# A change to a kernel

A Trainium2 kernel in raw Bass. Each change is traced through the code before it is run; then its result is given, and at the end why.

## The inputs

From the reference program:

~~~python
kernel_name = 'mk_audio_tower_d1_tok_audfeat512_r4_549df8'
~~~

The reference program's inputs, by name, type and shape:

~~~text
x: float32 [32, 1024, 48]
L0_tok_chan_w: float32 [64, 8]
L0_tok_chan_b: float32 [64, 8]
L0_tok_conv_w: float32 [128, 512, 8]
L0_tok_marker: float32 [128]
L0_attn_qkv_w: float32 [384, 128]
L0_attn_qkv_b: float32 [384]
L0_attn_out_w: float32 [128, 128]
L0_attn_out_b: float32 [128]
L0_ffn_Wg: float32 [128, 8]
L0_ffn_bg: float32 [8]
L0_ffn_W1: float32 [8, 128, 128]
L0_ffn_b1: float32 [8, 128]
L0_ffn_W2: float32 [8, 128, 128]
L0_ffn_b2: float32 [8, 128]
~~~

## The kernel

This version passes the check below. Parts that the changes do not touch are left out, as marked.

~~~python
from contextlib import ExitStack
import numpy as np
import concourse.bass as bass
from concourse import mybir
ALU = mybir.AluOpType
ACT = mybir.ActivationFunctionType
F32 = mybir.dt.float32
F32R = mybir.dt.float32r
I32 = mybir.dt.int32
AX = mybir.AxisListType
P = 128
BATCH, T_RAW, CHANS = 32, 1024, 48
PATCH, PER_CHAN, MAX_CHANS = 8, 8, 64
TOKENS = T_RAW // PATCH
HID = 128
HEADS, HD = 8, 16
EXPERTS = 8
KCH = PATCH * CHANS // P
GB = 4
GROUPS = BATCH // GB
GT = GB * TOKENS
TILES = BATCH + 1
MT = BATCH
EPS = 1e-5
SCALE = HD ** -0.5
XSLOTS = 4
EARLY = 5
COLS = {}
def _columns():
    at = 0
# ... lines 31 to 35 left out
        COLS[name] = (at, n)
        at += n
    return at
NCOLS = _columns()
def audio_tower_kernel(nc, xt, convw, consts, wqkv, wo, w1, w2, b2bd, out):
# ... lines 41 to 43 left out
    with ctx:
# ... lines 45 to 48 left out
        cst = sb("cst", [P, NCOLS])
        def const(name):
            at, n = COLS[name]
            return cst[:, at:at + n]
        conv_sb = sb("conv_sb", [P, KCH, PER_CHAN, HID])
        weff = sb("weff", [P, KCH, HID])
        cbw = sb("cbw", [P, KCH, HID])
        ones = sb("ones", [P, P])
        pe_bias = sb("pe_bias", [P, HID])
        x_sb = sb("x_sb", [P, XSLOTS, KCH, GT])
        h = sb("h", [P, TILES, HID])
        stats = sb("stats", [P, TILES, 6])
# ... lines 61 to 63 left out
        wqkv_sb = sb("wqkv_sb", [P, 5, HID])
        wo_sb = sb("wo_sb", [P, HID])
        ident_r = sb("ident_r", [P, P], F32R)
        ones_head = sb("ones_head", [P, 2, 32])
        xn = sb("xn", [P, 2, GB, HID])
        xnT = sb("xnT", [P, 2, GT])
        xnT_m = sb("xnT_m", [P, 1])
# ... lines 71 to 81 left out
        negm = [sb(f"negm{s}", [P, P], F32R) for s in range(2)]
# ... lines 83 to 91 left out
        km_pad = sb("km_pad", [P, P])
# ... lines 93 to 95 left out
        km_stack = sb("km_stack", [P, HEADS // 2, P], F32R)
        qm_shift = sb("qm_shift", [P, 2 * 120 + HEADS])
        vm_heads, bv_wide = cbw[:, 0, :], cbw[:, 1, :]
# ... lines 99 to 106 left out
        w1_sb = conv_flat[:, 0:EXPERTS * HID].rearrange("p (e n) -> p e n", e=EXPERTS)
        w2_sb = conv_flat[:, EXPERTS * HID:2 * EXPERTS * HID].rearrange("p (e n) -> p e n", e=EXPERTS)
        b2_sb = conv_flat[:, 2 * EXPERTS * HID:(2 * EXPERTS + GB) * HID].rearrange("p (b n) -> p b n", b=GB)
# ... lines 110 to 117 left out
        at = TILES * P
# ... lines 119 to 124 left out
        wgrpT = sb("wgrpT", [P, P])
        banks = ctx.enter_context(nc.psum_tensor("banks", [P, 8, 512], F32))
        def bank(n, k=1):
            return banks[:, n:n + k, :].rearrange("p a b -> p (a b)")
        consts_in = sem("consts_in")
        conv_in = sem("conv_in")
        weights_in = sem("weights_in")
        ffn_in = sem("ffn_in")
        x_in = [sem(f"x_in{s}") for s in range(XSLOTS)]
# ... lines 134 to 143 left out
        bias_sum = sem("bias_sum")
        setup_xn = sem("setup_xn")
        stats_done = sem("stats_done")
# ... lines 147 to 149 left out
        pe_bias_done = sem("pe_bias_done")
        weff_done = sem("weff_done")
        tok_done = sem("tok_done")
        h_done = sem("h_done")
# ... lines 154 to 156 left out
        xn_done = sem("xn_done")
        ready = {k: sem(f"{k}_ready") for k in ("xnT", "q", "qp", "k", "kp", "v", "smk", "out")}
        taken = {k: sem(f"{k}_taken") for k in ("xnT", "q", "qp", "k", "kp", "v", "smk", "out")}
        setup_ready = sem("setup_ready")
        setup_taken = sem("setup_taken")
        marker_set = sem("marker_set")
# ... lines 163 to 206 left out
        def groups(eng, step):
            step(0, 0)
            with eng.Fori(1, GROUPS - 4, 2) as g:
# ... lines 210 to 213 left out
        def between(steps, g, e):
            if isinstance(g, int) and g < 3 and e % 3 == 1:
# ... lines 216 to 218 left out
        def ffn_groups(eng, experts):
            for g in range(3):
                experts(g)
            with eng.Fori(3, GROUPS - 1, 1) as g:
                experts(g)
            experts(GROUPS - 1)
            experts(GROUPS, BATCH)
        def part(n):
            return slice(0, EARLY * GB) if n == 0 else slice(EARLY * GB, TILES)
        @block.sync
        def _(sp):
            sp.dma_start(cst[:, :], consts).then_inc(consts_in, 16)
            sp.dma_start(conv_sb[:, :, :, :], convw).then_inc(conv_in, 16)
            for g in range(XSLOTS):
# ... lines 233 to 245 stand in the diff
                    dst = parts_dram[bass.ds(g, 1), which].rearrange("g h a d n -> g a h d n")[0, part]
                    sp.dma_start(dst, split[:, 2 * which + part, :].bitcast(F32)).then_inc(parts_out[which], 16)
            def stack_q(g, s):
                for e in range(2):
                    for j in range(4):
                        row = P // 2 * e + HD * j
                        src = parts_dram[bass.ds(g, 1), 0].rearrange(
                            "g (r e) a d n -> g e a d r n", e=2)[0, e, j // 2]
                        dst = q_stack[s][row:row + HD, e:HEADS:2, :, :].rearrange("p r b t -> p r (b t)")
                        sp.dma_start(dst.bitcast(F32), src).then_inc(q_stacked[s], 16)
            def stack_k(g, s):
                for e in range(2):
                    src = parts_dram[bass.ds(g, 1), 1].rearrange("g (r e) a d n -> g e (a d) r n", e=2)[0, e]
                    for j in range(2):
                        row = P // 2 * e + 2 * HD * j
                        dst = k_stack[s][row:row + 2 * HD, :, :, :].rearrange("p r b t -> p r (b t)")
                        sp.dma_start(dst.bitcast(F32), src).then_inc(k_stacked[s], 16)
            def hold(signal, value):
                sp.wait_ge(signal, value)
                if not isinstance(value, int):
                    sp.sem_inc(sp_held, 1)
            def put_both(g):
                hold(q_split, g + 1)
                put(0, g)
                hold(k_split, g + 1)
                put(1, g)
            def stack_both(g, s, late):
                if late:
                    hold(scored, (g - 1) * GB)
                hold(parts_out[0], (g + 1) * 32)
                stack_q(g, s)
                hold(parts_out[1], (g + 1) * 32)
                stack_k(g, s)
# ... lines 279 to 285 stand in the diff
                    row = P // 2 * e + HD * j
                    sp.dma_start(km_rows[row:row + HD, :],
                                 km_dram.rearrange("(r e) d -> e d r", e=2)[e],
# ... lines 289 to 294 stand in the diff
                put_both(g + 1)
            with sp.Fori(2, GROUPS - 3, 2) as g:
                ahead(g, 0)
                ahead(g + 1, 1)
            ahead(GROUPS - 2, 0)
            stack_both(GROUPS - 1, 1, True)
            def store(g):
                sp.wait_ge(y_taken, (g + 1) * EXPERTS)
                sp.dma_start(out[bass.ds(g * GB, GB), 1:TOKENS + 1, :].rearrange("b t c -> t b c"),
                             h[:, bass.ds(g * GB, GB), :]).then_inc(stored, 16)
            with sp.Fori(0, GROUPS, 1) as g:
                store(g)
            sp.wait_ge(y_taken, (GROUPS + 1) * EXPERTS)
            sp.dma_start(out[:, 0, :], h[0:BATCH, MT, :]).then_inc(stored, 16)
            sp.wait_ge(stored, 16 * (GROUPS + 1))
        @block.gpsimd
        def _(pool):
            def hold(signal, value):
                pool.wait_ge(signal, value)
                if not isinstance(value, int):
# ... lines 315 to 317 left out
            def stage_a(g, s, first):
                hold(xn_done, g + 1)
                if first:
                    pool.wait_ge(marker_set, 1)
                pool.tensor_tensor(h[:, bass.ds(g * GB, GB), :], h[:, bass.ds(g * GB, GB), :],
                                   obias[:, :].rearrange("p (a n) -> p a n", a=1).to_broadcast([P, GB, HID]),
                                   ALU.add).then_inc(h_biased, 1)
                for which, halves in ((0, ("q", "qp")), (1, ("k", "kp"))):
                    x32 = q32[:, :, :] if which == 0 else k_all[:, bass.ds(g * GB, GB), :]
# ... lines 327 to 329 left out
                    hold(taken[halves[0]], g + 1)
                    hold(taken[halves[1]], g + 1)
                    if which == 0 and (not isinstance(g, int) or g >= 1):
                        hold(ready["smk"], g)
                    pool.tensor_tensor(x32, rope_a[:, which], rope_b[:, which],
                                       ALU.add).then_inc(rope_summed, 1)
                    hold(rope_summed, 2 * g + which + 1)
                    if not isinstance(g, int) or g >= 1:
# ... lines 338 to 343 left out
            def keep_v(g, s):
                hold(taken["v"], g + 1)
                pool.tensor_copy(v_all[:, bass.ds(g * GB, GB), :], v_fix[:, s]).then_inc(v_kept, 1)
# ... lines 347 to 352 left out
            def keep(g, s):
                hold(x2t_taken, g + 1)
                pool.tensor_copy(x2T[:, bass.ds(g * GT, GT)], xnT[:, s, :]).then_inc(x2_kept, 1)
            def regroup(g):
                if not isinstance(g, int) or g >= 1:
                    hold(wT_ready, g)
                pool.tensor_copy(wgrp[:, :].rearrange("p (b e) -> p b e", b=GB),
                                 gate[:, bass.ds(g * GB, GB), :]).then_inc(wgrp_done, 1)
# ... lines 361 to 372 left out
            pool.tensor_copy(x2T[:, GROUPS * GT:], xnT[:, 0, 0:P]).then_inc(x2_kept, 1)
# ... lines 374 to 378 left out
        def _(act):
            act.wait_ge(consts_in, 16)
            nc.scalar.copy(ident_r[:, :], const("ident")).then_inc(ident_r_done, 1)
            def take_x2(g):
# ... lines 383 to 387 left out
                nc.scalar.copy(xnT[:, s, :], bank(6)).then_inc(x2t_taken, 1)
            def take_xnT(g, s):
                act.wait_ge(ready["xnT"], g + 1)
                nc.scalar.copy(xnT[:, s, :], bank(6)).then_inc(taken["xnT"], 1)
            def take_v(g, s):
                act.wait_ge(ready["v"], g + 1)
                if not isinstance(g, int) or g >= 2:
                    act.wait_ge(v_kept, g - 1)
                nc.scalar.copy(v_fix[:, s], bank(7).rearrange("p (b n) -> p b n", b=GB)).then_inc(taken["v"], 1)
            def take_smk(g):
                act.wait_ge(ready["smk"], g + 1)
                nc.scalar.copy(smk_sb[:, bass.ds(g * GB, GB), :], bank(7).rearrange("p (b n) -> p b n", b=GB)[:, :, 0:HEADS]
                               ).then_inc(taken["smk"], 1)
            def exps(n, b, late):
# ... lines 402 to 408 left out
                at, _ = COLS["hide_high"]
# ... lines 410 to 442 left out
            def take_last_x2():
# ... lines 444 to 446 left out
                nc.scalar.copy(xnT[:, 0, 0:P], bank(6)[:, 0:P]).then_inc(x2t_taken, 1)
# ... lines 448 to 451 left out
            def gelu(n, e, cols, late):
# ... lines 453 to 455 left out
                else:
                    act.wait_ge(pv_done, BATCH)
                at, _ = COLS["b1"]
                nc.scalar.activation(hid[:, e % 2, 0:cols], bank(e % 2)[:, 0:cols], ACT.Gelu,
                                     bias=cst[:, at + e:at + e + 1]).then_inc(gelu_done, 1)
            def experts(g, cols=GT):
                static = isinstance(g, int)
                rows = GB * EXPERTS if cols == GT else EXPERTS
                for e in range(EXPERTS):
                    gelu(g * EXPERTS + e, e, cols, not static or g >= 1 or e >= 2)
                    if e == 1:
                        act.wait_ge(wT_ready, g + 1)
                        if not static or g >= 1:
                            act.wait_ge(b2_ready, g)
                        nc.scalar.copy(wgrpT[0:rows, 0:min(cols, P)],
                                       bank(5)[0:rows, 0:min(cols, P)]).then_inc(wT_taken, 1)
                    between(BETWEEN, g, e)
            ffn_groups(act, experts)
        @block.vector
        def _(dve):
            v = nc.vector
            links = [0]
            def link(ins):
# ... lines 479 to 533 stand in the diff
                t = [ln_tmp[:, c, 0:n] for c in range(5)]
                y = rstd[:, tiles]
                v.tensor_tensor(t[0], me, mo, ALU.add)
                v.tensor_tensor(t[1], me, mo, ALU.subtract)
                link(v.tensor_tensor(t[2], se, so, ALU.add))
                link(v.tensor_tensor(t[3], t[1], t[1], ALU.mult))
                link(v.scalar_tensor_tensor(out=t[1], in0=t[3], scalar=float(HID) / 4, in1=t[2],
                                            op0=ALU.mult, op1=ALU.add))
                link(v.tensor_scalar(t[4], t[1], 1.0 / HID, EPS, ALU.mult, ALU.add))
                link(v.tensor_scalar(y.bitcast(I32), t[4].bitcast(I32), -0.5, float(0x5f3759df),
                                     ALU.mult, ALU.add))
                for _ in range(3):
                    link(v.tensor_tensor(t[1], y, y, ALU.mult))
                    link(v.scalar_tensor_tensor(out=t[2], in0=t[1], scalar=-0.5, in1=t[4],
                                                op0=ALU.mult, op1=ALU.mult))
                    link(v.scalar_tensor_tensor(out=y, in0=t[2], scalar=1.5, in1=y,
# ... lines 550 to 565 stand in the diff
            v.tensor_tensor(qm[:, 1:2], bank(3)[:, 1:2], cst[:, bias_at + 2:bias_at + 3],
                            ALU.add).then_inc(km_set, 1)
            dve.wait_ge(km_set, 1)
            v.tensor_scalar(km_pad[:, :].rearrange("p (a n) -> p a n", a=4)[:, :, 0:HEADS],
                            const("headmask").rearrange("p (a h) -> p a h", a=1).to_broadcast([P, 4, HEADS]),
                            qm[:, 1:2], None, ALU.mult)
            v.tensor_scalar(qm_shift[:, 120:120 + HEADS], const("headmask"), qm[:, 0:1], None, ALU.mult)
            v.tensor_scalar(qm_tiled[:, :, :],
                            const("headmask").rearrange("p (a h) -> p a h", a=1).to_broadcast([P, 16, HEADS]),
                            qm[:, 0:1], None, ALU.mult)
            v.tensor_copy(vm_row[:, :], bank(3)[0:1, 128:256])
            at, _ = COLS["low_key"]
            low_key = cst[:, at:at + 1]
            link(v.tensor_tensor(vm_heads[:, :], bank(3)[:, 128:256], const("headrows"), ALU.mult))
            v.scalar_tensor_tensor(out=one_parts[:, :], in0=const("headrows"), scalar=low_key,
                                   in1=const("headrows"), op0=ALU.mult, op1=ALU.subtract)
            link(v.tensor_scalar(vm_hid[:, :], vm_heads[:, :], low_key, None, ALU.mult))
            v.tensor_tensor(vm_parts[:, :], vm_hid[:, :], vm_heads[:, :], ALU.subtract)
            at, _ = COLS["parity"]
            for e in range(2):
                v.tensor_scalar(wo_head[:, e, :], wo_sb[:, :], cst[:, at + e:at + e + 1], None, ALU.mult)
# ... lines 587 to 598 stand in the diff
                table = const("cos" if c % 2 == 0 else "sin")
                dst = (rope_a if c % 2 == 0 else rope_b)[:, c // 2]
                dve.wait_ge(ready[name], g + 1)
                if not isinstance(g, int) or g >= 1:
                    dve.wait_ge(rope_summed, 2 * g - 1 + c // 2)
                v.scalar_tensor_tensor(out=dst, in0=bank(bank_of).rearrange("p (b t) -> p b t", b=GB),
                                       scalar=cst[:, bias_at + c:bias_at + c + 1],
                                       in1=table.rearrange("p (a t) -> p a t", a=1).to_broadcast([P, GB, TOKENS]),
                                       op0=ALU.add, op1=ALU.mult).then_inc(taken[name], 1)
            def negmax_of(n, b, s, smk_ready, late):
                dve.wait_ge(max_scored, n + 1)
                v.tensor_reduce(negmax[:, b % 2, :], bank(0, 2).rearrange("p (h t) -> p h t", h=HEADS),
                                AX.X, ALU.max, negate=True).then_inc(row_max, 1)
                dve.wait_ge(row_max, n + 1)
                if smk_ready is not None:
                    dve.wait_ge(taken["smk"], smk_ready)
                if late:
                    dve.wait_ge(scored, n - 1)
                wide = [t.rearrange("p (a h) -> p a h", a=1).to_broadcast([P, 4, HEADS])
                        for t in (smk_sb[:, bass.ds(n, 1), :].rearrange("p a h -> p (a h)"),
                                  negmax[:, b % 2, :])]
                v.scalar_tensor_tensor(out=negm[b % 2][:, :].rearrange("p (a n) -> p a n", a=4)[:, :, 0:HEADS],
                                       in0=wide[0], scalar=-1.0, in1=wide[1], op0=ALU.mult, op1=ALU.min
# ... lines 622 to 626 left out
            def norm(n, b, s):
# ... lines 628 to 631 left out
                v.tensor_tensor(attT[:, s, b], od[:, 0:256].rearrange("p (e t) -> p e t", e=2),
                                rec[:, b % 2:b % 2 + 1, :].to_broadcast([P, 2, TOKENS]),
                                ALU.mult).then_inc(norm_done, 1)
            def take_out(g):
                dve.wait_ge(ready["out"], g + 1)
                dve.wait_ge(h_biased, g + 1)
                v.tensor_tensor(grp(h, g), bank(6).rearrange("p (b n) -> p b n", b=GB), grp(h, g),
                                ALU.add).then_inc(taken["out"], 1)
                dve.wait_ge(taken["out"], g + 2)
                for b in range(GB):
                    ins = v.bn_stats(stats[:, bass.ds(g * GB + b, 1), :].rearrange("p a n -> p (a n)"),
                                     h[:, bass.ds(g * GB + b, 1), :].rearrange("p a n -> p (a n)"))
                ins.then_inc(stats_done, 1)
            def stack_km():
                dve.wait_ge(km_in, 8 * 16)
                low, _ = COLS["low_row"]
                at, _ = COLS["row_parity"]
                link(v.tensor_scalar(km_hid[:, :], km_rows[:, :], cst[:, low:low + 1], None, ALU.mult))
                link(v.tensor_tensor(km_parts[:, :], km_rows[:, :], km_hid[:, :], ALU.subtract))
                for r in range(HEADS // 2):
                    ins = v.tensor_scalar(
                        km_stack[:, r, :].rearrange("p (a n) -> p a n", a=4)[:, :, 2 * r:2 * r + 2],
# ... lines 654 to 666 stand in the diff
            def x2(g):
                s = g % 2
                if g >= 2:
                    dve.wait_ge(x2t_ready, g - 1)
                else:
                    dve.wait_ge(ready["xnT"], GROUPS)
                for b in range(GB):
                    ins = normalize(xn[:, s, b, :], g * GB + b)
                ins.then_inc(x2n_done, 1)
            def take_logits(g, n=GB):
                dve.wait_ge(logits_ready, g + 1)
                v.tensor_tensor(logits[:, g * GB:g * GB + n, :],
                                bank(7)[:, 0:n * P].rearrange("p (b e) -> p b e", b=n)[:, :, 0:EXPERTS],
                                const("bg").rearrange("p (a e) -> p a e", a=1).to_broadcast([P, n, EXPERTS]),
                                ALU.add).then_inc(logits_taken, 1)
            def wide(t):
                n = t.shape[-1]
                return t.rearrange("p (n a) -> p n a", a=1).to_broadcast([P, n, EXPERTS])
            def best(scores, top, pick, tmp, t):
                n = t.stop - t.start
                rank = const("rank").rearrange("p (a e) -> p a e", a=1).to_broadcast([P, n, EXPERTS])
                link(v.tensor_reduce(top, scores, AX.X, ALU.max))
                link(v.tensor_tensor(tmp, scores, wide(top), ALU.is_equal))
                link(v.tensor_tensor(tmp, tmp, rank, ALU.mult))
                link(v.tensor_reduce(gs[:, 7, t], tmp, AX.X, ALU.max))
                link(v.tensor_tensor(pick, tmp, wide(gs[:, 7, t]), ALU.is_equal))
            def gates_up_to_gap(n):
# ... lines 694 to 696 left out
                link(v.scalar_tensor_tensor(out=gt[:, 3, t], in0=gt[:, 0, t], scalar=-3.0e38,
                                            in1=logits[:, t, :], op0=ALU.mult, op1=ALU.add))
                best(gt[:, 3, t], gs[:, 1, t], gt[:, 1, t], gt[:, 2, t], t)
                v.tensor_tensor(gs[:, 2, t], gs[:, 1, t], gs[:, 0, t], ALU.subtract).then_inc(gap_done, 1)
            def gates_from_gap(n):
                t = part(n)
                dve.wait_ge(gap_exp, n + 1)
                link(v.tensor_scalar(gs[:, 4, t], gs[:, 3, t], 1.0, None, ALU.add))
                link(v.reciprocal(gs[:, 5, t], gs[:, 4, t]))
                link(v.tensor_tensor(gs[:, 6, t], gs[:, 5, t], gs[:, 3, t], ALU.mult))
                v.tensor_tensor(gt[:, 2, t], gt[:, 0, t], wide(gs[:, 5, t]), ALU.mult)
                link(v.tensor_tensor(gt[:, 3, t], gt[:, 1, t], wide(gs[:, 6, t]), ALU.mult))
                v.tensor_tensor(gate[:, t, :], gt[:, 2, t], gt[:, 3, t], ALU.add).then_inc(gate_done, 1)
                dve.wait_ge(gate_done, n + 1)
            def dve_step(g, s):
# ... lines 712 to 722 left out
                if static and g == GROUPS - 2:
                    dve.wait_ge(stats_done, GROUPS + g - 1)
# ... lines 725 to 727 left out
                if last:
                    dve.wait_ge(stats_done, GROUPS + g - 1)
# ... lines 730 to 768 left out
            for half in range(2):
                link(v.tensor_reduce(mq[:, half, 0:1], bank(7)[:, 256 * half:256 * half + P + 1], AX.X, ALU.max))
                v.tensor_scalar(mq[:, half, 1:2], mq[:, half, 0:1], -SCALE, None,
                                ALU.mult).then_inc(mq_max, 1)
            gates_from_gap(0)
            def last_scales():
                dve.wait_ge(stats_done, 2 * GROUPS)
                layernorm_scales((GROUPS - 2) * GB, 2 * GB)
                x2(6)
            def marker_norm():
                for half in range(2):
                    dve.wait_ge(mq_exp, half + 1)
                    link(v.reciprocal(mq[:, half, 3:4], mq[:, half, 2:3]))
                    v.tensor_scalar(pmq[:, half, :], pmq[:, half, :], mq[:, half, 3:4], None,
                                    ALU.mult).then_inc(mq_norm, 1)
# ... lines 784 to 788 left out
            def marker_heads():
                dve.wait_ge(mq_step, 4)
                link(v.tensor_tensor(mq_sel[:, :, :],
                                     bank(7)[:, 0:BATCH * HEADS].rearrange("p (b h) -> p b h", b=BATCH),
                                     const("headmask").rearrange("p (a h) -> p a h", a=1)
                                     .to_broadcast([P, BATCH, HEADS]), ALU.mult))
                v.tensor_reduce(attT_m[:, :], mq_sel[:, :, :], AX.X, ALU.add).then_inc(mq_att, 1)
            def marker_residual():
                dve.wait_ge(mq_step, 5)
                link(v.tensor_tensor(h[0:BATCH, MT, :], bank(6)[0:BATCH, 0:HID], h[0:BATCH, MT, :], ALU.add))
                link(v.bn_stats(stats[:, MT, :], h[:, MT, :]))
                layernorm_scales(MT, 1)
                dve.wait_ge(x2t_ready, GROUPS - 1)
                normalize(xn[:, 0, 0, :], MT).then_inc(x2n_done, 1)
# ... lines 803 to 807 left out
            def add_y(m, e, g, tiles, rows):
                dve.wait_ge(y_ready, m + 1)
                for b in range(tiles):
                    t = h[0:rows, bass.ds(g * GB + b, 1), :].rearrange("p a n -> p (a n)")
                    w = gate[0:rows, bass.ds(g * GB + b, 1), e]
                    ins = v.scalar_tensor_tensor(out=t, in0=bank(2 + e % 2)[0:rows, b * P:b * P + P],
                                                 scalar=w, in1=t, op0=ALU.mult, op1=ALU.add)
                ins.then_inc(y_taken, 1)
                dve.wait_ge(y_taken, m + 1)
            def add_experts(g, cols=GT):
                tiles, rows = (GB, P) if cols == GT else (1, BATCH)
                for e in range(EXPERTS):
                    add_y(g * EXPERTS + e, e, g, tiles, rows)
                    between(BETWEEN, g, e)
                    if e == 3:
                        dve.wait_ge(b2_ready, g + 1)
                        t = h[0:rows, bass.ds(g * GB, tiles), :]
                        v.tensor_tensor(t, bank(4)[0:rows, 0:tiles * P].rearrange("p (b n) -> p b n", b=tiles),
                                        t, ALU.add).then_inc(b2_taken, 1)
                        dve.wait_ge(b2_taken, g + 1)
            ffn_groups(dve, add_experts)
        @block.tensor
        def _(pe):
# ... lines 831 to 841 stand in the diff
                for b in range(GB):
                    for j in range(KCH):
# ... lines 844 to 861 stand in the diff
                    pe.wait_ge(taken["kp"], g)
                if not isinstance(g, int) or g >= 3:
                    pe.wait_ge(taken["out"], g - 2)
                for b in range(GB):
                    ins = nc.tensor.transpose(bank(6)[:, b * P:(b + 1) * P], xn[:, s, b, :], ident)
                ins.then_inc(ready["xnT"], 1)
            def project(name, g, s):
                if name in ("q", "qp"):
                    pe.wait_ge(taken["xnT"], g + 1)
                if name == "q" and (not isinstance(g, int) or g >= 1):
                    pe.wait_ge(taken["v"], g)
                if name in ("k", "kp"):
                    pe.wait_ge(taken[{"k": "q", "kp": "qp"}[name]], g + 1)
                c = ("q", "qp", "k", "kp").index(name)
                mm(bank(7 if c % 2 == 0 else 6), wqkv_sb[:, c, :], xnT[:, s, :], start=True,
                   stop=True).then_inc(ready[name], 1)
            def project_v(g, s):
                pe.wait_ge(taken["smk"], g + 1)
                for b in range(GB):
                    ins = mm(bank(7)[:, b * P:(b + 1) * P], xnT[:, s, b * P:(b + 1) * P], wqkv_sb[:, 4, :],
                             start=True, stop=True)
                ins.then_inc(ready["v"], 1)
            def marker_scores(g):
                pe.wait_ge(taken["k"], g + 1)
                pe.wait_ge(q_split, g + 1)
                for b in range(GB):
                    ins = mm(bank(7)[:, b * P:(b + 1) * P], q32[:, b, :], km_pad[:, :],
                             start=True, stop=True)
                ins.then_inc(ready["smk"], 1)
            def project_out(g, s, x2_before=0):
                pe.wait_ge(norm_done, (g + 1) * GB)
                if isinstance(g, int) and g == GROUPS - 1:
                    pe.wait_ge(taken["out"], g + 1)
                elif x2_before:
                    pe.wait_ge(x2t_taken, x2_before)
                else:
                    pe.wait_ge(taken["kp"], g + 4)
                for b in range(GB):
                    for e in range(2):
                        ins = mm(bank(6)[:, b * P:(b + 1) * P], attT[:, s, b, e, :], wo_head[:, e, :],
                                 start=(e == 0), stop=(e == 1))
                ins.then_inc(ready["out"], 1)
# ... lines 904 to 913 left out
            def score(n, b, s):
# ... lines 915 to 918 left out
                for r in range(HEADS // 2):
                    at = r % 2 * 2 * P
# ... lines 921 to 934 left out
            def weigh(n, b, s):
# ... lines 936 to 938 left out
                mm(od[:, 0:256].rearrange("p (e t) -> p e t", e=2), vm_parts[:, :],
                   pmk_parts[:, b % 2:b % 2 + 1, :].to_broadcast([P, 2, TOKENS]), start=True, stop=False)
                for r in range(HEADS // 2):
                    mm(od[32 * r:32 * r + 32, 0:256], v_fix[:, s, b, 32 * r:32 * r + 32],
                       probs[:, b % 2, 2 * r:2 * r + 2, :].rearrange("p e t -> p (e t)"),
                       start=False, stop=True)
                mm(od[:, 256:384], one_parts[:, :], pmk_parts[:, b % 2, :], start=True, stop=False)
                for e in range(2):
                    for r in range(HEADS // 2):
                        ins = mm(od[32 * r:32 * r + 32, 256:384], ones_head[:, e, :],
                                 probs[:, b % 2, 2 * r + e, :], start=False, stop=(e == 1))
                ins.then_inc(pv_done, 1)
            def x2(g, before=None, count=None):
# ... lines 952 to 957 left out
                for b in range(GB):
                    ins = nc.tensor.transpose(bank(6)[:, b * P:(b + 1) * P], xn[:, s, b, :], ident)
                ins.then_inc(x2t_ready, 1)
            wg_at, _ = COLS["wg"]
            def gate_logits(g, before=None, tiles=GB):
                s = g % 2
                pe.wait_ge(x2t_taken, g + 1)
                if g == 0:
                    pe.wait_ge(taken["v"], GROUPS)
                else:
                    pe.wait_ge(logits_taken, g)
                if before is not None:
                    pe.wait_ge(*before)
                for b in range(tiles):
                    ins = mm(bank(7)[:, b * P:(b + 1) * P], xnT[:, s, b * P:(b + 1) * P],
                             cst[:, wg_at:wg_at + P], start=True, stop=True)
                ins.then_inc(logits_ready, 1)
            def landed(g, s):
                if isinstance(g, int):
                    return 16 * NQ * (g // 2 + 1), 16 * NK * (g // 2 + 1)
# ... lines 978 to 990 stand in the diff
            def step(g, s):
                static = isinstance(g, int)
                first = static and g == 0
                ahead = not (static and g + 2 >= GROUPS)
                last = static and g == GROUPS - 1
                n = g * GB
                score(n, 0, s)
                if not first:
                    weigh(n - 1, GB - 1, 1 - s)
                score_max(n + 2, 2, s, None)
                if ahead:
                    transposes(g + 2, s)
                if not last:
                    project_v(g + 1, 1 - s)
                else:
                    x2(2, taken["out"], g)
# ... lines 1007 to 1009 left out
                if ahead:
                    project("q", g + 2, s)
                    project("qp", g + 2, s)
                elif not last:
                    x2(0, taken["out"], g)
# ... lines 1015 to 1021 left out
                if ahead:
                    project("k", g + 2, s)
                    project("kp", g + 2, s)
# ... lines 1025 to 1044 left out
            for half in range(2):
                at = 256 * half
# ... lines 1047 to 1070 left out
            def marker_out():
                pe.wait_ge(mq_att, 1)
                mm(bank(6)[0:BATCH, 0:HID], attT_m[:, :], wo_sb[:, :], start=True, stop=True).then_inc(mq_step, 1)
            def last_x2():
                pe.wait_ge(x2n_done, GROUPS + 1)
                nc.tensor.transpose(bank(6)[:, 0:P], xn[:, 0, 0, :], ident).then_inc(x2t_ready, 1)
# ... lines 1077 to 1081 left out
            pe.wait_ge(ffn_in, 48)
# ... lines 1083 to 1095 left out
            def gates_up(g, tiles, rows, late):
# ... lines 1097 to 1101 left out
                idn = ident if tiles == GB else cst[0:BATCH, COLS["ident"][0]:COLS["ident"][0] + BATCH]
                mm(bank(5)[0:tiles * EXPERTS, 0:rows], src, idn, start=True, stop=True).then_inc(wT_ready, 1)
# ... lines 1104 to 1131 left out
def kernel(**inputs):
# ... lines 1133 to 1173 left out
    b2bd = np.zeros((P, GB, HID), f)
# ... lines 1175 to 1189 left out
~~~

## The check

Each version is built for the chip and then run in the instruction-level simulator with its race detector on. The run must end, and the outputs must be finite and agree with the reference within bounds. A version can fail by a data race, a semaphore race, a deadlock, NaN or inf, wrong values, a read of memory that it has not written, or a refusal by the build. The simulator fills memory that was never written with NaN and refuses most reads of bytes that still belong to an earlier tile. The race detector takes semaphore waits and drains, with what follows from them, as order. Queue order serves between TensorE's matmuls and transposes, except in the row-tile case below; on another engine it does not order a compute instruction's write after an earlier compute instruction's read, whatever the distance. It also counts as data races, when nothing orders them, two engines on one PSUM bank and 32-partition quadrant, reads included; two matmuls from different row tiles of one tiling mode into one bank and quadrant; and two Pool instructions in which different Q7 cores both read or both write the same 16 partitions, the cores being counted from each operand's start partition. A wait on an engine's compute instruction covers its earlier compute instructions. Most reads of SBUF or PSUM bytes last written under another tensor's name are refused, padding included.

## Change 1, to the kernel above

~~~diff
--- before.py
+++ after.py
@@ -233,13 +233,11 @@
                 sp.dma_start(x_sb[:, g, :, :], xt[g]).then_inc(x_in[g], 16)
             sp.dma_start(wqkv_sb[:, :, :], wqkv).then_inc(weights_in, 16)
             sp.dma_start(wo_sb[:, :], wo).then_inc(weights_in, 16)
-            for g in range(XSLOTS, GROUPS):
+            def x_again(g):
                 sp.wait_ge(tok_done, g - XSLOTS + 1)
                 sp.dma_start(x_sb[:, g - XSLOTS, :, :], xt[g]).then_inc(x_in[g - XSLOTS], 16)
-            sp.wait_ge(weff_done, 2)
-            sp.dma_start(w1_sb[:, :, :], w1).then_inc(ffn_in, 16)
-            sp.dma_start(w2_sb[:, :, :], w2).then_inc(ffn_in, 16)
-            sp.dma_start(b2_sb[:, :, :], b2bd).then_inc(ffn_in, 16)
+            x_again(XSLOTS)
+            x_again(XSLOTS + 1)
             sp.wait_ge(pool_memsets, 2)
             def put(which, g):
                 for part in range(2):
@@ -279,7 +277,9 @@
             sp.wait_ge(km_set, 1)
             sp.dma_start(km_dram, qm[:, 1:2]).then_inc(km_out, 16)
             put_both(0)
+            x_again(XSLOTS + 2)
             stack_both(0, 0, False)
+            x_again(XSLOTS + 3)
             sp.wait_ge(km_out, 16)
             for e in range(2):
                 for j in range(4):
@@ -289,6 +289,10 @@
                                  allow_slow_non_contiguous=True).then_inc(km_in, 16)
             put_both(1)
             stack_both(1, 1, False)
+            sp.wait_ge(weff_done, 2)
+            sp.dma_start(w1_sb[:, :, :], w1).then_inc(ffn_in, 16)
+            sp.dma_start(w2_sb[:, :, :], w2).then_inc(ffn_in, 16)
+            sp.dma_start(b2_sb[:, :, :], b2bd).then_inc(ffn_in, 16)
             put_both(2)
             def ahead(g, s):
                 stack_both(g, s, True)
@@ -479,55 +483,6 @@
                 links[0] += 1
                 ins.then_inc(dve_chain, 1)
                 dve.wait_ge(dve_chain, links[0])
-            v.memset(ones[:, :], 1.0).then_inc(h_done, 1)
-            v.memset(km_pad[:, :], 0.0).then_inc(taken["out"], 1)
-            v.memset(qm_shift[:, :], 0.0).then_inc(h_done, 1)
-            v.memset(wgrpT[:, :], 0.0)
-            v.memset(km_stack[:, :, :].bitcast(F32), 0.0)
-            for s in range(2):
-                v.memset(negm[s][:, :].bitcast(F32), 0.0)
-            link(v.memset(ones_head[:, :, :], 0.0))
-            for e in range(2):
-                v.memset(ones_head[:, e, HD * e:HD * e + HD], 1.0)
-            v.memset(h[:, MT, :], 0.0).then_inc(memsets_done, 1)
-            dve.wait_ge(memsets_done, 1)
-            dve.wait_ge(consts_in, 16)
-            dve.wait_ge(conv_in, 16)
-            for table, acc in (("cb", cbw), ("cw", weff)):
-                at, _ = COLS[table]
-                for d in range(PER_CHAN):
-                    for j in range(KCH):
-                        c = at + j * PER_CHAN + d
-                        w = cst[:, c:c + 1]
-                        if d == 0:
-                            ins = v.tensor_scalar(acc[:, j, :], conv_sb[:, j, d, :], w, None, ALU.mult)
-                        else:
-                            ins = v.scalar_tensor_tensor(out=acc[:, j, :], in0=conv_sb[:, j, d, :], scalar=w,
-                                                         in1=acc[:, j, :], op0=ALU.mult, op1=ALU.add)
-                    if d < PER_CHAN - 1:
-                        link(ins)
-                ins.then_inc(weff_done, 1)
-            dve.wait_ge(bias_sum, 1)
-            v.tensor_tensor(pe_bias[:, :], bank(2)[:, 0:HID], const("pe"), ALU.add).then_inc(pe_bias_done, 1)
-            dve.wait_ge(pe_bias_done, 1)
-            at, _ = COLS["marker"]
-            link(v.tensor_copy(h[0:BATCH, MT, :], cst[0:BATCH, at:at + HID]))
-            link(v.bn_stats(stats[:, MT, :], h[:, MT, :]))
-            def grp(t, g):
-                return t[:, bass.ds(g * GB, GB), :]
-            def tok(g, s):
-                dve.wait_ge(tok_done, g + 1)
-                v.tensor_tensor(grp(h, g), bank(s).rearrange("p (b n) -> p b n", b=GB),
-                                pe_bias[:, :].rearrange("p (a n) -> p a n", a=1).to_broadcast([P, GB, HID]),
-                                ALU.add).then_inc(h_done, 1)
-                dve.wait_ge(h_done, g + 3)
-                for b in range(GB):
-                    ins = v.bn_stats(stats[:, bass.ds(g * GB + b, 1), :].rearrange("p a n -> p (a n)"),
-                               h[:, bass.ds(g * GB + b, 1), :].rearrange("p a n -> p (a n)"))
-                ins.then_inc(stats_done, 1)
-            with dve.Fori(0, GROUPS - 1, 2) as g:
-                tok(g, 0)
-                tok(g + 1, 1)
             def layernorm_scales(first, n):
                 tiles = bass.ds(first, n)
                 me, se, mo, so = (stats[:, tiles, c] for c in (1, 2, 4, 5))
@@ -550,16 +505,73 @@
                                                 op0=ALU.add, op1=ALU.mult))
                 link(v.scalar_tensor_tensor(out=shift[:, tiles], in0=t[0], scalar=-0.5, in1=y,
                                             op0=ALU.mult, op1=ALU.mult))
-            dve.wait_ge(stats_done, GROUPS)
-            layernorm_scales(0, TILES)
             def normalize(dst, n):
                 return v.tensor_scalar(dst, h[:, bass.ds(n, 1), :].rearrange("p a n -> p (a n)"),
                                        rstd[:, bass.ds(n, 1)], shift[:, bass.ds(n, 1)], ALU.mult, ALU.add)
+            v.memset(ones[:, :], 1.0).then_inc(h_done, 1)
+            v.memset(km_pad[:, :], 0.0).then_inc(taken["out"], 1)
+            v.memset(qm_shift[:, :], 0.0).then_inc(h_done, 1)
+            v.memset(wgrpT[:, :], 0.0)
+            v.memset(km_stack[:, :, :].bitcast(F32), 0.0)
+            for s in range(2):
+                v.memset(negm[s][:, :].bitcast(F32), 0.0)
+            link(v.memset(ones_head[:, :, :], 0.0))
+            for e in range(2):
+                v.memset(ones_head[:, e, HD * e:HD * e + HD], 1.0)
+            v.memset(h[:, MT, :], 0.0).then_inc(memsets_done, 1)
+            dve.wait_ge(memsets_done, 1)
+            dve.wait_ge(consts_in, 16)
+            at, _ = COLS["marker"]
+            link(v.tensor_copy(h[0:BATCH, MT, :], cst[0:BATCH, at:at + HID]))
+            link(v.bn_stats(stats[:, MT, :], h[:, MT, :]))
+            layernorm_scales(MT, 1)
             normalize(xn[:, 1, 0, :], MT).then_inc(setup_xn, 1)
+            dve.wait_ge(conv_in, 16)
+            for table, acc in (("cw", weff), ("cb", cbw)):
+                at, _ = COLS[table]
+                for d in range(PER_CHAN):
+                    for j in range(KCH):
+                        c = at + j * PER_CHAN + d
+                        w = cst[:, c:c + 1]
+                        if d == 0:
+                            ins = v.tensor_scalar(acc[:, j, :], conv_sb[:, j, d, :], w, None, ALU.mult)
+                        else:
+                            ins = v.scalar_tensor_tensor(out=acc[:, j, :], in0=conv_sb[:, j, d, :], scalar=w,
+                                                         in1=acc[:, j, :], op0=ALU.mult, op1=ALU.add)
+                    if d < PER_CHAN - 1:
+                        link(ins)
+                ins.then_inc(weff_done, 1)
+            dve.wait_ge(bias_sum, 1)
+            v.tensor_tensor(pe_bias[:, :], bank(2)[:, 0:HID], const("pe"), ALU.add).then_inc(pe_bias_done, 1)
+            dve.wait_ge(pe_bias_done, 1)
+            def grp(t, g):
+                return t[:, bass.ds(g * GB, GB), :]
+            def make_xn(g, s):
+                if not isinstance(g, int) or g >= 2:
+                    dve.wait_ge(ready["xnT"], g - 1)
+                for b in range(GB):
+                    ins = normalize(xn[:, s, b, :], g * GB + b)
+                ins.then_inc(xn_done, 1)
+            def tok(g, s):
+                dve.wait_ge(tok_done, g + 1)
+                v.tensor_tensor(grp(h, g), bank(s).rearrange("p (b n) -> p b n", b=GB),
+                                pe_bias[:, :].rearrange("p (a n) -> p a n", a=1).to_broadcast([P, GB, HID]),
+                                ALU.add).then_inc(h_done, 1)
+                dve.wait_ge(h_done, g + 3)
+                for b in range(GB):
+                    ins = v.bn_stats(stats[:, bass.ds(g * GB + b, 1), :].rearrange("p a n -> p (a n)"),
+                               h[:, bass.ds(g * GB + b, 1), :].rearrange("p a n -> p (a n)"))
+                ins.then_inc(stats_done, 1)
+            tok(0, 0)
+            tok(1, 1)
+            dve.wait_ge(stats_done, 2)
+            layernorm_scales(0, 2 * GB)
+            make_xn(0, 0)
+            make_xn(1, 1)
             dve.wait_ge(setup_ready, 1)
             v.tensor_copy(xnT_m[:, :], bank(3)[:, 0:1]).then_inc(setup_taken, 1)
             bias_at, _ = COLS["bias"]
-            v.tensor_scalar(bv_wide[:, :], ones[:, :], cst[:, bias_at + 4:bias_at + 5], None,
+            v.tensor_scalar(bv_wide, ones[:, :], cst[:, bias_at + 4:bias_at + 5], None,
                             ALU.mult).then_inc(setup_taken, 1)
             dve.wait_ge(setup_ready, 2)
             v.tensor_tensor(qm[:, 0:1], bank(3)[:, 0:1], cst[:, bias_at:bias_at + 1], ALU.add)
@@ -587,12 +599,6 @@
             v.tensor_tensor(obias[:, :], bank(3)[:, 256:384], const("ob"), ALU.add).then_inc(marker_set, 1)
             dve.wait_ge(marker_set, 1)
             v.tensor_tensor(h[0:BATCH, MT, :], h[0:BATCH, MT, :], obias[0:BATCH, :], ALU.add)
-            def make_xn(g, s):
-                if not isinstance(g, int) or g >= 2:
-                    dve.wait_ge(ready["xnT"], g - 1)
-                for b in range(GB):
-                    ins = normalize(xn[:, s, b, :], g * GB + b)
-                ins.then_inc(xn_done, 1)
             def take(name, g):
                 c = ("q", "qp", "k", "kp").index(name)
                 bank_of = {"q": 7, "qp": 6, "k": 7, "kp": 6}[name]
@@ -654,13 +660,23 @@
                         cst[:, at:at + 2].rearrange("p (a e) -> p a e", a=1).to_broadcast([P, 4, 2]),
                         km_parts[:, r:r + 1].bitcast(F32), None, ALU.mult)
                 ins.then_inc(km_stacked, 1)
-            make_xn(0, 0)
-            make_xn(1, 1)
-            for name in ("q", "qp", "k", "kp"):
-                take(name, 0)
+            tok(2, 0)
+            take("q", 0)
+            take("qp", 0)
+            tok(3, 1)
+            take("k", 0)
+            take("kp", 0)
+            tok(4, 0)
+            tok(5, 1)
+            take("q", 1)
+            take("qp", 1)
+            tok(6, 0)
+            take("k", 1)
+            take("kp", 1)
+            tok(7, 1)
+            dve.wait_ge(stats_done, GROUPS)
+            layernorm_scales(2 * GB, BATCH - 2 * GB)
             make_xn(2, 0)
-            for name in ("q", "qp", "k", "kp"):
-                take(name, 1)
             stack_km()
             negmax_of(0, 0, 0, 1, False)
             negmax_of(1, 1, 0, None, False)
@@ -831,11 +847,10 @@
             mm = nc.tensor.matmul
             pe.wait_ge(memsets_done, 1)
             pe.wait_ge(consts_in, 16)
+            ident = const("ident")
+            pe.wait_ge(setup_xn, 1)
+            nc.tensor.transpose(bank(3)[:, 0:P], xn[:, 1, 0, :], ident).then_inc(setup_ready, 1)
             pe.wait_ge(weff_done, 1)
-            for j in range(KCH):
-                ins = mm(bank(2)[:, 0:HID], ones[:, :], cbw[:, j, :], start=(j == 0), stop=(j == KCH - 1))
-            ins.then_inc(bias_sum, 1)
-            pe.wait_ge(weff_done, 2)
             def tok(g, slot, landed):
                 pe.wait_ge(x_in[slot], landed)
                 pe.wait_ge(h_done, g + 1)
@@ -844,18 +859,21 @@
                         ins = mm(bank(slot % 2)[:, b * P:(b + 1) * P], x_sb[:, slot, j, b * P:(b + 1) * P],
                                  weff[:, j, :], start=(j == 0), stop=(j == KCH - 1))
                 ins.then_inc(tok_done, 1)
-            with pe.Fori(0, GROUPS - XSLOTS + 1, XSLOTS) as g:
-                for slot in range(XSLOTS):
-                    tok(g + slot, slot, g * (16 // XSLOTS) + 16)
-            ident = const("ident")
-            pe.wait_ge(setup_xn, 1)
-            nc.tensor.transpose(bank(3)[:, 0:P], xn[:, 1, 0, :], ident).then_inc(setup_ready, 1)
-            pe.wait_ge(setup_taken, 2)
-            pe.wait_ge(weights_in, 32)
-            mm(bank(3)[:, 0:1], wqkv_sb[:, 0, :], xnT_m[:, 0:1], start=True, stop=True)
-            mm(bank(3)[:, 1:2], wqkv_sb[:, 2, :], xnT_m[:, 0:1], start=True, stop=True)
-            mm(bank(3)[:, 128:256], xnT_m[:, 0:1].to_broadcast([P, P]), wqkv_sb[:, 4, :], start=True, stop=True)
-            mm(bank(3)[:, 256:384], bv_wide[:, :], wo_sb[:, :], start=True, stop=True).then_inc(setup_ready, 1)
+            def tok_static(g):
+                tok(g, g % XSLOTS, 16 * (g // XSLOTS + 1))
+            tok_static(0)
+            tok_static(1)
+            pe.wait_ge(weff_done, 2)
+            for j in range(KCH):
+                ins = mm(bank(2)[:, 0:HID], ones[:, :], cbw[:, j, :], start=(j == 0), stop=(j == KCH - 1))
+            ins.then_inc(bias_sum, 1)
+            def setup():
+                pe.wait_ge(setup_taken, 2)
+                pe.wait_ge(weights_in, 32)
+                mm(bank(3)[:, 0:1], wqkv_sb[:, 0, :], xnT_m[:, 0:1], start=True, stop=True)
+                mm(bank(3)[:, 1:2], wqkv_sb[:, 2, :], xnT_m[:, 0:1], start=True, stop=True)
+                mm(bank(3)[:, 128:256], xnT_m[:, 0:1].to_broadcast([P, P]), wqkv_sb[:, 4, :], start=True, stop=True)
+                mm(bank(3)[:, 256:384], bv_wide, wo_sb[:, :], start=True, stop=True).then_inc(setup_ready, 1)
             def transposes(g, s):
                 pe.wait_ge(xn_done, g + 1)
                 if not isinstance(g, int) or g >= 1:
@@ -978,13 +996,24 @@
                 return (g - s) * (8 * NQ) + 16 * NQ, (g - s) * (8 * NK) + 16 * NK
             pe.wait_ge(ident_r_done, 1)
             pe.wait_ge(marker_set, 1)
-            for g in range(2):
-                transposes(g, g)
-                for name in ("q", "qp", "k", "kp"):
-                    project(name, g, g)
-                marker_scores(g)
-                if g == 0:
-                    project_v(0, 0)
+            tok_static(2)
+            setup()
+            transposes(0, 0)
+            tok_static(3)
+            project("q", 0, 0)
+            project("qp", 0, 0)
+            tok_static(4)
+            project("k", 0, 0)
+            project("kp", 0, 0)
+            tok_static(5)
+            marker_scores(0)
+            project_v(0, 0)
+            transposes(1, 1)
+            tok_static(6)
+            for name in ("q", "qp", "k", "kp"):
+                project(name, 1, 1)
+            tok_static(7)
+            marker_scores(1)
             score_max(0, 0, 0, landed(0, 0))
             score_max(1, 1, 0, None)
             pe.wait_ge(km_stacked, 1)
~~~

### Trace

1. The diff, hunk by hunk.
   - SP, x loads: the loop over g = 4..7 becomes `x_again(4)` and `x_again(5)` up front. It touches `x_sb` slots 0 and 1, `tok_done` and `x_in`. The three FFN loads leave this place.
   - SP, later: `x_again(6)` follows `put_both(0)` and `x_again(7)` follows `stack_both(0, 0, False)`.
   - SP, after `stack_both(1, 1, False)`: the `weff_done` wait and the `w1`, `w2` and `b2` loads into `conv_flat`.
   - DVE, setup: the memsets and weff work move below the helpers. The marker layernorm runs first through `layernorm_scales(MT, 1)`, `cw` comes before `cb`, tokens 0 and 1 are handled early, and `make_xn` moves up.
   - DVE, body: `tok(2..7)` is interleaved with `take`, followed by scales for tiles 8..31.
   - PE, start: the setup transpose comes first, then `tok_static(0)` and `(1)`, the bias sum in bank 2, and the bank 3 matmuls wrapped in `setup()`.
   - PE, body: `tok_static(2)`, `setup()`, transposes and projections are interleaved after two existing waits.

2. SP front. `x_again(4)` waits `tok_done >= 1` and writes slot 0. `x_again(5)` waits `tok_done >= 2` and writes slot 1. PE's `tok` increments `tok_done` on its last matmul, so the slot has been read. `x_in[0]` reaches 32 only after PE has passed its wait for 16. PE gives both `tok_done` increments without needing a further load, provided `weff` is ready. This part closes.

3. DVE marker start. Is `h[:, MT, :]` ordered? Its memset increments `memsets_done`, which is waited; the copy and `bn_stats` are each linked. `layernorm_scales(MT, 1)` reads `stats[:, MT]` after that link, and its last operation is linked, so `rstd` and `shift` are final when `normalize(xn[:, 1, 0, :], MT)` reads them. The increment goes to `setup_xn`. PE's first transpose waits `setup_xn >= 1`, reads `xn[:, 1, 0, :]`, writes bank 3 and increments `setup_ready` to 1. Every byte has a writer.

4. weff. The loop now does `("cw", weff)` first, so `weff_done` 1 means `weff` and 2 means `cbw`. PE waits 1 before the token matmuls and 2 before the `cbw` matmuls, which matches the new order. The final `ins` of a table is its last j, and an increment from an engine's compute instruction covers its earlier compute instructions.

5. Token counts. `h_done` receives 2 from the memsets, then one per token group. `tok_static(0)` waits 1 and `tok_static(1)` waits 2, both met by the memsets. They write banks 0 and 1. DVE's `tok(0, 0)` waits `tok_done >= 1`, adds into h and waits `h_done >= 3`; `tok(1, 1)` waits 4. PE's bias sum comes after both token groups and DVE waits `bias_sum` before either; PE reaches it without DVE's `tok`. No cycle forms here.

6. Early `make_xn`. Does `make_xn(1, 1)` overwrite `xn[:, 1, 0, :]` under the setup transpose? The transpose precedes both token groups on PE. DVE has waited `tok_done >= 2`, and that wait covers earlier PE instructions, so the overwrite is ordered. Similarly, `bv_wide` lies in `cbw[:, 1, :]`, read by the bias matmuls; DVE has waited `bias_sum` before writing it. The reuse of `ln_tmp` by `layernorm_scales(0, 8)` follows the linked final read of the first call. All three close.

7. DVE next waits `setup_ready >= 1` (met), copies `xnT_m` and writes `bv_wide`, which brings `setup_taken` to 2. Its next wait is `dve.wait_ge(setup_ready, 2)`. Which instruction gives the second increment? It is `mm(bank(3)[:, 256:384], bv_wide, wo_sb[:, :], start=True, stop=True).then_inc(setup_ready, 1)`, now inside `setup()`. Defining the function emits nothing; only the call does.

8. Where is `setup()` called? PE's program after `bias_sum` consists of definitions, then:
   - `pe.wait_ge(ident_r_done, 1)`
   - `pe.wait_ge(marker_set, 1)`
   - `tok_static(2)`
   - `setup()`

   `ident_r_done` comes from ACT after `consts_in`, so it is met. Who raises `marker_set`? The printed increment is DVE's `v.tensor_tensor(obias[:, :], bank(3)[:, 256:384], const("ob"), ALU.add).then_inc(marker_set, 1)`. That operation reads the product of the last matmul in `setup()`. It stands after DVE's `wait_ge(setup_ready, 2)`.

9. Values by hand. In the old order PE issued the bank 3 matmuls before these two waits: `setup_ready` went 1, 2, DVE raised `marker_set` to 1, and PE passed. In the new order `setup_ready` is 1 when PE arrives at `marker_set >= 1`, with `marker_set` at 0. DVE sits at `setup_ready >= 2` with the value 1. PE cannot issue `setup()` until `marker_set` is 1, and DVE cannot issue the `obias` add until `setup_ready` is 2. The two waits form a closed cycle.

10. Could another increment break it? Lines of the DVE block are left out between `qm` and `obias`, but they all follow `wait_ge(setup_ready, 2)`. DVE's own `dve.wait_ge(marker_set, 1)` directly after the `obias` add treats that add as the first increment, and Pool's `pool.wait_ge(marker_set, 1)` before reading `obias` does too. No other printed line increments either semaphore.

11. The other engines at that point. SP has done `x_again(4)` and `(5)`, then waits `km_set >= 1`, which DVE raises after `setup_ready` 2. Pool's `stage_a` is held on `taken["q"]`. ACT waits on `ready["xnT"]`, given by PE's `transposes`, which lie behind the same stuck wait. Nobody outside the cycle can free it.

12. Remaining places, briefly. The later FFN loads follow DVE's second `weff_done`, so `conv_sb` has been read. `tok_static(g)` gives slot g % 4 and landing values 16 for g < 4 and 32 for g = 4..7, which matches `x_in`. These lie after the stuck point or raise no conflict.

13. Weighing. The accesses executed before the stall, in steps 2 to 6, are ordered, so no race or unwritten read is expected ahead of it. The cycle between PE at `marker_set >= 1` and DVE at `setup_ready >= 2` depends on no timing and arises on every schedule. The forecast is a deadlock, with PE and DVE holding each other and the rest queued behind.

Verdict before the run: it deadlocks (chance of passing: 2 in 100).

### Result

The version deadlocked.

~~~text
DeadlockException: Deadlock detected!
simulate(): machine quiescent with 30 timeline(s) still parked — deadlock:
  core 0 I-1204: parked on SemWait { wait: SyncWait { sync_type: semaphore, id: 148, ant_name: Some("setup_ready"), wait_mode: sem_ge_imm, wait_value: Some(2), wait_reg: None }, receive_overhead_ns: 7 }
  core 0 I-2900: parked on SemWait { wait: SyncWait { sync_type: semaphore, id: 150, ant_name: Some("marker_set"), wait_mode: sem_ge_imm, wait_value: Some(1), wait_reg: None }, receive_overhead_ns: 12 }
  core 0 I-345: parked on SemWait { wait: SyncWait { sync_type: semaphore, id: 150, ant_name: Some("marker_set"), wait_mode: sem_ge_imm, wait_value: Some(1), wait_reg: None }, receive_overhead_ns: 35 }
[cut]
~~~

## Trying a fix

Steps 8 and 9 found this: I-1204 is DVE parked at `setup_ready` 2, and I-2900 and I-345, likely PE and Pool, are parked at `marker_set` 1. PE's `marker_set` wait belongs after `setup()`; the bank 0 and 1 reads it once covered need an `h_done` wait.

~~~diff
--- before.py
+++ after.py
@@ -996,7 +996,7 @@
                 return (g - s) * (8 * NQ) + 16 * NQ, (g - s) * (8 * NK) + 16 * NK
             pe.wait_ge(ident_r_done, 1)
-            pe.wait_ge(marker_set, 1)
             tok_static(2)
             setup()
+            pe.wait_ge(marker_set, 1)
             transposes(0, 0)
             tok_static(3)
@@ -1015,4 +1015,5 @@
             tok_static(7)
             marker_scores(1)
+            pe.wait_ge(h_done, GROUPS + 2)
             score_max(0, 0, 0, landed(0, 0))
             score_max(1, 1, 0, None)
~~~

`setup()` now needs only `setup_taken` and `weights_in`, so `setup_ready` reaches 2 and DVE raises `marker_set`. The count 10 in `h_done` is 2 memsets plus 8 groups; PE issues `tok_static(7)` before that wait, so no cycle forms, and DVE's bank 1 read precedes `score_max`. The interleaved `tok` and `take` waits close by count. The remaining risk is a left-out alias of `weff` or `x_sb`, whose last reads now come later. Chance of passing: 76 in 100.

The patched version passed the check.

The run confirms that the cycle is gone and nothing behind it fails; the patched version was not run on a chip. The patch keeps the change. Not both "bank 0 and 1 reads" need the `h_done` wait: `taken["k"]` at 2 covers bank 0's. For bank 1 no run tested it alone, and `score_max` is left out.

## Why change 1 failed

The deciding rule comes from the code: each increment is queued behind the other engine's wait. The wait on `marker_set` stands in the passing kernel too. There PE issued the bank 3 matmuls inline, ahead of that wait, and this kept it safe. A chip would be harmed too (not run): the Trainium skill's "Debugging Trainium Hangs" lists an unsatisfiable set of semaphore waits as a cause of hangs.

The trace in hindsight. The forecast was right, by the true cause. Steps 8 and 9 decided it.

Step 11 is false where it says "Pool's `stage_a` is held on `taken["q"]`". `make_xn(0, 0)` has already raised `xn_done` to 1, and `if first:` then brings `pool.wait_ge(marker_set, 1)`, which stands before the `taken` waits. The two instructions parked on `marker_set` agree with this. Its conclusion that nothing outside frees the cycle still holds.

Step 10 is false where it says that lines of the DVE block are left out between `qm` and `obias`. The listing and the diff together print all of them, and none increments `setup_ready` or `marker_set`, so its conclusion stands. Lines are left out elsewhere in the kernel; the message settles that no increment in them met either wait.

The trace did not follow bank 1 from DVE's `tok(7, 1)` to PE's first `score_max`. The patched version orders the two through `h_done`; whether the left-out lines of `score_max` did so already is not shown.

To carry over. When a change turns inline instructions into a function called later, check every wait between the old place and the call: none may need an increment that depends on what the function issues.
